# A change to a kernel

A Trainium2 kernel in Tile. Each change is traced through the code before it is run; then its result is given, and at the end why.

## The inputs

The reference program's inputs, by name, type and shape:

~~~text
x: float32 [625, 1024]
src: int32 [20000]
dst: int32 [20000]
edge_type_2: int32 [20000]
L0_gnn_ln_weight: float32 [1024]
L0_gnn_W_rel: float32 [2, 1024, 286]
L0_gnn_W_root: float32 [1024, 286]
L0_gnn_conv_bias: float32 [286]
L0_gnn_wo_weight: float32 [286, 1024]
L0_ffn_rW: float32 [1024, 8]
L0_ffn_rb: float32 [8]
L0_ffn_W1: float32 [8, 1024, 256]
L0_ffn_b1: float32 [8, 256]
L0_ffn_W2: float32 [8, 256, 1024]
L0_ffn_b2: float32 [8, 1024]
L0_ffn_sW1: float32 [2, 1024, 256]
L0_ffn_sb1: float32 [2, 256]
L0_ffn_sW2: float32 [2, 256, 1024]
L0_ffn_sb2: float32 [2, 1024]
~~~

## The kernel

This version passes the check below. Parts that the changes do not touch are left out, as marked.

~~~python
from contextlib import ExitStack
import concourse.bass as bass
import concourse.tile as tile
from concourse import mybir
from concourse._compat import with_exitstack
from concourse.masks import make_identity
F32 = mybir.dt.float32
F16 = mybir.dt.float16
BF16 = mybir.dt.bfloat16
I32 = mybir.dt.int32
I16 = mybir.dt.int16
AF = mybir.ActivationFunctionType
ALU = mybir.AluOpType
AX = mybir.AxisListType
N = 625
D = 1024
# ... lines 17 to 20 left out
NE = 8
NS = 2
TP = 125
NT = N // TP
KD = D // 128
EP = 125
EC = E // EP
WD = 64
NW = 10
ND = NW * WD
SH = 313
PACK = 4096
ROUND = 1.5 * 2.0**23
SLACK = 384
BAND = [
    (max(0, (EP * c - SLACK) >> 11), min(NW - 1, (EP * c + EP - 1 + SLACK) >> 11))
    for c in range(EC)
]
QC = 32
NJ = 11
# ... lines 41 to 47 stand in the diff
FK = 96
NFK = 3
HK = H // 128
LN_EPS = 1e-5
T5_EPS = 1e-6
@with_exitstack
def dense_kernel(
    ctx: ExitStack,
    tc: tile.TileContext,
    x: bass.AP,
    src: bass.AP,
# ... lines 59 to 73 left out
    sW2: bass.AP,
    sb2: bass.AP,
    out: bass.AP,
):
    nc = tc.nc
    const = ctx.enter_context(tc.tile_pool(name="const", bufs=1))
    big = ctx.enter_context(tc.tile_pool(name="big", bufs=1))
    small = ctx.enter_context(tc.tile_pool(name="small", bufs=3))
    rows = ctx.enter_context(tc.tile_pool(name="rows", bufs=3))
    wts = ctx.enter_context(tc.tile_pool(name="wts", bufs=2))
    psum = ctx.enter_context(tc.tile_pool(name="psum", bufs=1, space=bass.MemoryType.PSUM))
    def ps_acc(name):
        return psum.tile([128, 512], F32, tag="acc", name=name, bufs=5)
    def ps_mm(name):
        return psum.tile([128, 512], F32, tag="mm", name=name, bufs=3)
    def bcast_rows(v, parts):
        return bass.AP(tensor=v.tensor, offset=v.offset, ap=[[0, parts], [1, v.shape[0]]])
    src_i = const.tile([EP, EC], I32, name="src_i")
    dst_i = const.tile([EP, EC], I32, name="dst_i")
    ety_i = const.tile([EP, EC], I32, name="ety_i")
    nc.sync.dma_start(src_i, src.rearrange("(p c) -> p c", p=EP))
    nc.scalar.dma_start(dst_i, dst.rearrange("(p c) -> p c", p=EP))
    nc.sync.dma_start(ety_i, edge_type.rearrange("(p c) -> p c", p=EP))
    xh = big.tile([TP, NT, D], F32, name="xh")
    for t in range(NT):
        nc.sync.dma_start(xh[:, t, :], x[t * TP : (t + 1) * TP, :])
# ... lines 100 to 108 left out
    b2x = const.tile([NS + NE, D], F32, name="b2x")
# ... lines 110 to 114 left out
    gbig = gnn.enter_context(tc.tile_pool(name="gbig", bufs=1))
    oneh = gnn.enter_context(tc.tile_pool(name="oneh", bufs=5))
    grow = gnn.enter_context(tc.tile_pool(name="grow", bufs=2))
# ... lines 118 to 121 left out
    wo_t = gbig.tile([FK, NFK, D], F32, name="wo_t")
# ... lines 123 to 125 left out
    experts = [(sW1[i], sW2[i]) for i in range(NS)] + [(W1[i], W2[i]) for i in range(NE)]
    loaded = {}
    def load_expert(i):
        w1 = wts.tile([128, KD, H], F32, tag="w1", name=f"w1_{i}")
        w2 = wts.tile([128, HK, D], F32, tag="w2", name=f"w2_{i}")
# ... lines 131 to 133 left out
    KEYS = R * N
    iota = const.tile([128, KEYS], F16, name="iota")
    nc.gpsimd.iota(iota, pattern=[[1, KEYS]], base=0, channel_multiplier=0,
# ... lines 137 to 140 left out
    nc.gpsimd.iota(lower, pattern=[[1, NE], [-1, NE]], base=0, channel_multiplier=0,
                   allow_small_or_imprecise_dtypes=True)
    nc.vector.tensor_scalar(lower, lower, 0.0, None, op0=ALU.is_gt)
# ... lines 144 to 146 left out
    nc.vector.scalar_tensor_tensor(key, ety_i, float(N), dst_i, op0=ALU.mult, op1=ALU.add)
    def rsqrt(v, scale, eps, name):
        c = small.tile([TP, 4], F32, tag="rsq", name=name)
        nc.vector.tensor_scalar(c[:, 0:1], v, scale, eps, op0=ALU.mult, op1=ALU.add)
        nc.scalar.activation(c[:, 1:2], c[:, 0:1], AF.Sqrt)
        nc.vector.reciprocal(c[:, 2:3], c[:, 1:2])
        nc.vector.scalar_tensor_tensor(c[:, 3:4], c[:, 2:3], c[:, 0:1], c[:, 2:3],
                                       op0=ALU.mult, op1=ALU.mult)
        nc.vector.tensor_scalar(c[:, 3:4], c[:, 3:4], -0.5, 1.5, op0=ALU.mult, op1=ALU.add)
# ... lines 156 to 158 left out
    def layernorm(row, h, name):
        st = small.tile([TP, 2, 6], F32, tag="st", name=name + "s")
        for s in range(2):
            nc.vector.bn_stats(st[:, s, :], row[:, s * 512 : (s + 1) * 512])
# ... lines 163 to 165 left out
        nc.vector.tensor_scalar(h, row, mv[:, 0:1], rstd, op0=ALU.subtract, op1=ALU.mult)
# ... lines 167 to 172 left out
    def norms(t):
        h = rows.tile([TP, D], F32, tag="h", name=f"h_{t}")
        layernorm(xh[:, t, :], h, f"ln1_{t}")
        hn = grow.tile([TP, D], F32, tag="hn", name=f"hn_{t}", bufs=1)
        ss = small.tile([TP, 1], F32, tag="ss", name=f"ss_{t}")
        nc.scalar.activation(hn, h, AF.Square, accum_out=ss)
        r2 = rsqrt(ss, 1.0 / D, T5_EPS, f"t5_{t}")
        nc.scalar.activation(hn, h, AF.Copy, scale=r2)
        nc.vector.tensor_add(xh[:, t, :], xh[:, t, :], h)
        hns[t] = hn
    nT = big.tile([128, KD, N], F32, tag="actT", name="nT")
    def to_columns(t, row, colT, scaled):
        for g in range(2):
            p = ps_mm(f"p_t{g}_{t}")
            pv = p[:, : 4 * TP].rearrange("p (k n) -> p k n", k=4)
            for k in range(4):
                at = (4 * g + k) * 128
                nc.tensor.transpose(pv[:, k, :], row[:, at : at + 128], ident[:TP, :TP])
            o = colT[:, 4 * g : 4 * g + 4, t * TP : (t + 1) * TP]
            if scaled:
                w = vT[:, 4 * g : 4 * g + 4][:, :, None].to_broadcast([128, 4, TP])
# ... lines 194 to 198 left out
    def count_pass(i, between):
        c0, cn = PASSES[i]
        accs = [ps_acc(f"cnt_{i}_{m}") for m in range(NM)]
        for c in range(EC):
            oh_s = oneh.tile([EP, NM * 128], F16, tag="oh_s", name=f"ohs_{i}_{c}")
            nc.vector.tensor_scalar(oh_s, iota[:EP, : NM * 128], srcf[:, c : c + 1], None,
                                    op0=ALU.is_equal)
            oh_k = oneh.tile([EP, 418], F16, tag="oh_k", name=f"ohk_{i}_{c}")
            nc.vector.tensor_scalar(oh_k[:, :cn], iota[:EP, c0 : c0 + cn], key[:, c : c + 1], None,
# ... lines 208 to 220 left out
    rows_of = [min(128, N - 128 * m) for m in range(NM)]
    def project():
        for m in range(NM):
            n = rows_of[m]
            for r in range(R):
                p = ps_mm(f"p_rel_{m}_{r}")
# ... lines 227 to 236 left out
    def aggregate(d, r):
        p = ps_mm(f"p_agg_{d}_{r}")
        at = r * N + d * TP
# ... lines 240 to 243 left out
        inv = small.tile([TP, 2], F32, tag="inv", name=f"inv_{d}_{r}")
        nc.vector.tensor_scalar(inv[:, 0:1], p[:TP, F : F + 1], 1.0, None, op0=ALU.max)
        nc.vector.reciprocal(inv[:, 1:2], inv[:, 0:1])
        nc.vector.scalar_tensor_tensor(agg[:, d, :], p[:TP, :F], inv[:, 1:2], agg[:, d, :],
                                       op0=ALU.mult, op1=ALU.add)
# ... lines 249 to 260 left out
    def output_proj(d):
# ... lines 262 to 267 left out
        for s in range(2):
            cols = slice(s * 512, (s + 1) * 512)
            p = ps_acc(f"p_y_{d}_{s}")
# ... lines 271 to 274 left out
            nc.vector.tensor_add(xh[:, d, cols], xh[:, d, cols], p[:TP, :])
        h2 = rows.tile([TP, D], F32, tag="h", name=f"h2_{d}")
        layernorm(xh[:, d, :], h2, f"ln2_{d}")
        h2s[d] = h2
    def between0(c):
        t, at = divmod(c, EC // NT)
# ... lines 281 to 292 left out
    h2T = big.tile([128, KD, N], F32, tag="actT", name="h2T")
# ... lines 294 to 309 left out
    hid = ctx.enter_context(tc.tile_pool(name="hid", bufs=2))
# ... lines 311 to 313 left out
    wT = const.tile([NS + NE, N], F32, name="wT")
    def route():
        full = [TP, NT, NE, NE]
        other = gates[:, :, None, :].to_broadcast(full)
        own = gates[:, :, :, None].to_broadcast(full)
        above = const.tile(full, F32, name="above")
        equal = const.tile(full, F32, name="equal")
        nc.vector.tensor_tensor(above, other, own, op=ALU.is_gt)
        nc.vector.tensor_tensor(equal, other, own, op=ALU.is_equal)
        nc.vector.tensor_mul(equal, equal, lower[:, None, :, :].to_broadcast(full))
        nc.vector.tensor_add(above, above, equal)
        sel = const.tile([TP, NT, NE], F32, name="sel")
        nc.vector.tensor_reduce(sel, above, axis=AX.X, op=ALU.add)
        nc.vector.tensor_scalar(sel, sel, 1.5, None, op0=ALU.is_lt)
        top = const.tile([TP, NT], F32, name="top")
        nc.vector.tensor_reduce(top, gates, axis=AX.X, op=ALU.max)
        ex = const.tile([TP, NT, NE], F32, name="ex")
        wide = [TP, NT, NE]
        nc.vector.tensor_sub(ex, gates, top[:, :, None].to_broadcast(wide))
# ... lines 333 to 335 left out
        nc.vector.tensor_reduce(tot, ex, axis=AX.X, op=ALU.add)
# ... lines 337 to 339 left out
        nc.vector.tensor_mul(w[:, :, NS:], ex, inv[:, :, None].to_broadcast(wide))
    def output_biases():
# ... lines 342 to 347 left out
        for d in range(NT):
            for s in range(2):
                cols = slice(s * 512, (s + 1) * 512)
                p = ps_acc(f"p_b2_{d}_{s}")
                nc.tensor.matmul(p[:TP, :], wT[:, d * TP : (d + 1) * TP], b2x[:, cols],
                                 start=True, stop=True)
                nc.vector.tensor_add(xh[:, d, cols], xh[:, d, cols], p[:TP, :])
    hTs = {}
    CUTS = ((0, 313), (313, N))
    def expert_in(i):
        w1, _ = loaded[i]
        hT = hid.tile([128, HK, N], F32, tag="hT", name=f"hT_{i}")
        for t in range(HK):
            b = KD + i * HK + t
            for a, z in CUTS:
                p = ps_mm(f"p_h_{i}_{t}_{a}")
# ... lines 364 to 366 left out
                nc.scalar.activation(hT[:, t, a:z], p[:, : z - a], AF.Gelu, bias=vT[:, b : b + 1])
        hTs[i] = hT
    def expert_out(i, store):
        _, w2 = loaded[i]
        for d in range(NT):
            for s in range(2):
                cols = slice(s * 512, (s + 1) * 512)
                p = ps_acc(f"p_o_{i}_{d}_{s}")
# ... lines 375 to 377 left out
                nc.vector.scalar_tensor_tensor(xh[:, d, cols], p[:TP, :], w[:, d, i : i + 1],
                                               xh[:, d, cols], op0=ALU.mult, op1=ALU.add)
                if store:
                    nc.gpsimd.dma_start(out[d * TP : (d + 1) * TP, cols], xh[:, d, cols])
# ... lines 382 to 392 left out
def sparse_kernel(
# ... lines 394 to 397 left out
    src: bass.AP,
# ... lines 399 to 413 left out
    sW2: bass.AP,
    sb2: bass.AP,
    out: bass.AP,
):
    nc = tc.nc
    def pool(stack, name, bufs=1, side="left", **kw):
        return stack.enter_context(tc.tile_pool(name=name, bufs=bufs, side=side,
                                                reuse_waits="tile", **kw))
    const = pool(ctx, "const")
    small = pool(ctx, "small", 3)
    psum = ctx.enter_context(tc.tile_pool(name="psum", bufs=1, space=bass.MemoryType.PSUM))
# ... lines 425 to 432 stand in the diff
        return psum.tile([128, 512], F32, tag="mm", name=name, bufs=3)
    def bcast_rows(v, parts):
        return bass.AP(tensor=v.tensor, offset=v.offset, ap=[[0, parts], [1, v.shape[0]]])
    gnn = ExitStack()
    gbig = pool(gnn, "gbig")
    gsum = pool(gnn, "gsum")
    rows = pool(gnn, "rows", NT)
    grow = pool(gnn, "grow", 2)
    cnts = ExitStack()
    cbig = pool(cnts, "cbig")
    crow = pool(cnts, "crow", 2)
    front = ExitStack()
    fbig = pool(front, "fbig", side="right")
# ... lines 446 to 449 left out
    for name, v, eng in (("ety", edge_type, nc.sync), ("dst", dst, nc.scalar), ("src", src, nc.sync)):
        ti = fbig.tile([EH, 2 * EP], I32, name=f"{name}_i")
# ... lines 452 to 454 left out
    vec = fbig.tile([NV, 128], F32, name="vec")
    lnw = fbig.tile([KD, 128], F32, name="lnw")
    nc.scalar.dma_start(lnw, ln_w.rearrange("(k p) -> k p", p=128))
    xh = gsum.tile([128, NT, D], F32, name="xh")
    wg = fbig.tile([128, KD, R + 1, F], F32, name="wg")
    def load_x(t, n):
        nc.sync.dma_start(xh[:, t : t + n, :], bass.AP(tensor=x.tensor, offset=x.offset + t * TP * D,
                                                       ap=[[D, 128], [TP * D, n], [1, D]]))
# ... lines 463 to 468 left out
    for r in PARTS:
        nc.sync.dma_start(xh[r, NT - 1, :], x[(NT - 1) * TP + r.start : (NT - 1) * TP + r.stop, :])
# ... lines 471 to 474 left out
    KEYS = R * ND
    iota = fbig.tile([128, 128], F16, name="iota")
    nc.gpsimd.iota(iota, pattern=[[1, 128]], base=0, channel_multiplier=0,
                   allow_small_or_imprecise_dtypes=True)
    iotk = fbig.tile([128, KEYS], F16, name="iotk")
    nc.gpsimd.iota(iotk, pattern=[[WD, NW], [ND, R], [1, WD]], base=0, channel_multiplier=0,
# ... lines 481 to 484 left out
        nc.gpsimd.memset(sixteenth[:, t : t + 1], 16.0 ** -t)
    mask = const.tile([TP, NT], I32, name="mask")
    for m in range(NT):
        nc.gpsimd.memset(mask[:, m : m + 1], 15 << 4 * m)
    lower = const.tile([TP, NE, NE], F32, name="lower")
    nc.gpsimd.iota(lower, pattern=[[1, NE], [-1, NE]], base=0, channel_multiplier=0,
                   allow_small_or_imprecise_dtypes=True)
    below = const.tile([TP, TP], F16, name="below")
    nc.gpsimd.iota(below, pattern=[[1, TP]], base=0, channel_multiplier=-1,
                   allow_small_or_imprecise_dtypes=True)
# ... lines 495 to 502 stand in the diff
    nc.gpsimd.memset(kt, 4096.0)
    for half in range(2):
        for i, (step, base) in enumerate(((1, NQ), (2, half), (2, 0))):
            nc.gpsimd.iota(kt[:, i, half * NH2 : (half + 1) * NH2], pattern=[[step, NH2]], base=base,
                           channel_multiplier=0, allow_small_or_imprecise_dtypes=True)
    nc.gpsimd.iota(kt[:, 0, 2 * NH2 :], pattern=[[1, NQ]], base=0, channel_multiplier=0,
                   allow_small_or_imprecise_dtypes=True)
    kq = const.tile([1, 4], F32, name="kq")
    nc.gpsimd.iota(kq, pattern=[[1, 4]], base=0, channel_multiplier=0, allow_small_or_imprecise_dtypes=True)
    nc.vector.memset(onec, 1.0)
# ... lines 513 to 532 left out
    bd = dram.tile([3, NS + NE, D], F32, name="bd")
    nc.gpsimd.dma_start(bd[:, :NS, :], bass.AP(tensor=sb2.tensor, offset=sb2.offset,
                                               ap=[[0, 3], [D, NS], [1, D]]))
    nc.gpsimd.dma_start(bd[:, NS:, :], bass.AP(tensor=b2.tensor, offset=b2.offset,
                                               ap=[[0, 3], [D, NE], [1, D]]))
    b23 = const.tile([3 * QC, D], BF16, name="b23")
    def bias_parts():
        b2x = io.tile([3 * QC, D], F32, tag="io", name="b2x")
# ... lines 541 to 543 left out
        b2h = rt.tile([3 * QC, D], BF16, name="b2h")
        for j in range(3):
            with tc.issue_after(named.ins):
# ... lines 547 to 553 left out
    wo_t = gbig.tile([128, 2, D], F32, name="wo_t")
# ... lines 555 to 559 left out
    SP_, KW_, VV_ = range(3)
    cols = fbig.tile([EP, 3, EC, 2], F16, name="cols")
    def edge_columns():
        rowf = fbig.tile([EH, 2, 2 * EP], F32, name="rowf")
        nc.vector.tensor_copy(rowf[:, 0], rows_i["src"])
        nc.vector.scalar_tensor_tensor(rowf[:, 1], rows_i["ety"], float(ND), rows_i["dst"],
                                       op0=ALU.mult, op1=ALU.add)
# ... lines 567 to 574 left out
        def pairs(v):
            return v.rearrange("p j c -> p c j")[:, :, :, None].to_broadcast(wide)
        with tc.issue_after(table.ins):
            nc.scalar.copy(column(cols[:, KW_]), pairs(pv[:, 1]))
        q = fbig.tile([EP, 3, 2, EH], F32, name="q")
        nc.vector.tensor_scalar(q[:, 0], pv[:, 0], -float(TP // 2), 1.0 / TP, op0=ALU.add, op1=ALU.mult)
        nc.vector.tensor_scalar(q[:, 1], q[:, 0], ROUND, -ROUND, op0=ALU.add, op1=ALU.add)
        nc.vector.scalar_tensor_tensor(q[:, 2], q[:, 1], -float(TP), pv[:, 0], op0=ALU.mult, op1=ALU.add)
        nc.scalar.copy(column(cols[:, SP_]), pairs(q[:, 2]))
        return nc.vector.tensor_scalar(column(cols[:, VV_].bitcast(I16)), pairs(q[:, 1]), 4096.0, 7168.0,
                                       op0=ALU.mult, op1=ALU.add)
    flagf = const.tile([1, 2], F32, name="flagf")
    deg = const.tile([TP, R * NT], F32, name="deg")
    def check():
        p = ps_mm("p_deg")
        nc.tensor.matmul(p[:1, : R * NT], onec[:TP], deg, start=True, stop=True)
        nc.vector.tensor_reduce(flagf[:, 0:1], p[:1, : R * NT], axis=AX.X, op=ALU.add)
        nc.vector.tensor_scalar(flagf[:, 0:1], flagf[:, 0:1], float(E), None, op0=ALU.not_equal)
    def rsqrt(v, eps, name, n=1):
        c = small.tile([TP, 4, NT], F32, tag="rsq", name=name)
# ... lines 595 to 601 stand in the diff
        nc.vector.scalar_tensor_tensor(c[2], c[1], -0.5, c[0], op0=ALU.mult, op1=ALU.mult)
        r = small.tile([TP, NT], F32, tag="rsqo", name=name + "o")[:, :n]
        nc.vector.scalar_tensor_tensor(r, c[2], 1.5, c[0], op0=ALU.add, op1=ALU.mult)
        return r
    def layernorm(row, h, name):
        st = small.tile([TP, 2, 6], F32, tag="st", name=name + "s")
        for s in range(2):
            nc.vector.bn_stats(st[:, s, :], row[:, s * 512 : (s + 1) * 512])
        mv = small.tile([TP, 2], F32, tag="mv", name=name + "m")
        nc.vector.bn_aggr(mv, st.rearrange("p a b -> p (a b)"))
        rstd = rsqrt(mv[:, 1:2], LN_EPS, name + "r")
        nc.vector.tensor_scalar(h, row, mv[:, 0:1], rstd, op0=ALU.subtract, op1=ALU.mult)
# ... lines 614 to 616 left out
        p = ps_mm("p_lnw")
        nc.tensor.transpose(p[:, :KD], lnw, ident[:KD, :KD])
        nc.scalar.copy(lT, p[:, :KD])
    def transpose_vec():
        p = ps_mm("p_vec")
        nc.tensor.transpose(p[:, :NV], vec, ident[:NV, :NV])
        nc.vector.tensor_copy(vT, p[:, :NV])
    hs = {}
    mv = const.tile([TP, NT, 2], F32, name="mv1")
    rstd = const.tile([TP, NT], F32, name="rstd")
    sc2 = const.tile([TP, 2, NT], F32, name="sc2")
# ... lines 628 to 634 stand in the diff
        last = nc.vector.tensor_scalar(neg, mv[:, t, 0:1], -1.0, None, op0=ALU.mult)
        h = rows.tile([TP, D], F32, tag="h", name=f"h_{t}")
# ... lines 637 to 643 stand in the diff
        n = b - a
        var = mv[:, a:b, 1]
        nc.vector.tensor_copy(rstd[:, a:b], rsqrt(var, LN_EPS, f"ln1_{a}", n))
        ms = small.tile([TP, NT], F32, tag="ms", name=f"ms_{a}")
        nc.vector.tensor_mul(ms[:, :n], var, rstd[:, a:b])
        nc.vector.tensor_mul(ms[:, :n], ms[:, :n], rstd[:, a:b])
        r = rsqrt(ms[:, :n], T5_EPS, f"t5_{a}", n)
        nc.vector.tensor_mul(sc2[:, 0, a:b], r, rstd[:, a:b])
        nc.vector.tensor_mul(sc2[:, 1, a:b], sc2[:, 0, a:b], sixteenth[:, a:b])
# ... lines 653 to 659 stand in the diff
            p = ps_mm(f"p_t{g}_{t}")
            pv = p[:, : 4 * TP].rearrange("p (k n) -> p k n", k=4)
            for k in range(4):
                at = (4 * g + k) * 128
                nc.tensor.transpose(pv[:, k, :], row[:, at : at + 128], ident[:TP, :TP])
            o = colT[:, 4 * g : 4 * g + 4, t * TP : (t + 1) * TP]
            if scaled and g:
                v = nc.vector.tensor_mul(o, pv, lT[:, 4:8][:, :, None].to_broadcast([128, 4, TP]))
            elif scaled:
                for k in range(4):
                    a = nc.scalar.activation(o[:, k, :], pv[:, k, :], AF.Copy, scale=lT[:, k : k + 1])
            else:
                nc.scalar.copy(o, pv)
        if scaled and t == 0:
            evicted.extend((a, v))
    CT = cbig.tile([TP, NT, KEYS], BF16, name="CT")
    def count_out(w, acc):
        xi = crow.tile([TP, R * WD], I32, tag="xi", name=f"xi_{w}")
        nc.scalar.activation(xi, acc[:TP, : R * WD], AF.Copy, scale=256.0)
        five = [TP, NT, R * WD]
        ct = crow.tile(five, I32, tag="ct", name=f"ct_{w}")
        nc.vector.tensor_tensor(ct, xi[:, None, :].to_broadcast(five),
                                mask[:, :, None].to_broadcast(five), op=ALU.bitwise_and)
# ... lines 683 to 687 left out
    for c in range(EC):
        if groups and len(groups[-1]) < GROUP and BAND[groups[-1][0]] == BAND[c]:
            groups[-1].append(c)
        else:
            groups.append([c])
    def count_windows(between):
        accs = {}
        for cs in groups:
            c0, g = cs[0], len(cs)
            lo, hi = BAND[c0]
            kn = (hi - lo + 1) * 128
            oh_s = oneh.tile([EP, GROUP, 128], F16, tag="oh_s", name=f"ohs_{c0}")
            oh_k = oneh.tile([EP, GROUP, 256], F16, tag="oh_k", name=f"ohk_{c0}")
            def both(what, n):
                return [EP, g, n // 2, 2], cols[:, what, c0 : c0 + g][:, :, None, :].to_broadcast([EP, g, n // 2, 2])
            def halves(v):
                return v.rearrange("p g (a b) -> p g a b", b=2)
            order = ExitStack()
# ... lines 706 to 712 stand in the diff
            nc.vector.tensor_tensor(os, row[:, None].to_broadcast(shape), key, op=ALU.is_equal)
            nc.vector.tensor_tensor(os, os, both(VV_, 128)[1], op=ALU.mult)
            shape, key = both(KW_, kn)
            row = iotk[:EP, lo * 128 : lo * 128 + kn].rearrange("p (a b) -> p a b", b=2)
            nc.vector.tensor_tensor(halves(oh_k[:, :g, :kn]), row[:, None].to_broadcast(shape), key,
                                    op=ALU.is_equal)
            order.close()
            for i, c in enumerate(cs):
                for w in range(lo, hi + 1):
                    first = c == 0 or BAND[c - 1][1] < w
                    last = c == EC - 1 or BAND[c + 1][0] > w
                    if first:
                        accs[w] = ps_acc(f"cnt_{w}")
                    nc.tensor.matmul(accs[w][:, : R * WD], oh_s[:, i, :],
                                     oh_k[:, i, (w - lo) * 128 : (w - lo + 1) * 128],
                                     start=first, stop=last)
                    if last:
# ... lines 730 to 736 left out
    def project(i):
        r, m = divmod(i, NT)
        r = (r - 1) % (R + 1)
        p = ps_acc(f"p_pr_{m}_{r}")
# ... lines 741 to 743 left out
        if r < R:
            rest = crow.tile([TP, F], F32, tag="rest", name=f"rest_{m}_{r}")
# ... lines 746 to 750 left out
        else:
            nc.vector.scalar_tensor_tensor(agg[:, m, :], p[:TP, :F], sc2[:, 0, m : m + 1], cb,
                                           op0=ALU.mult, op1=ALU.add)
    def aggregate(d, r):
        p = ps_mm(f"p_agg_{d}_{r}")
        at = r * ND + d * TP
# ... lines 757 to 761 left out
        inv = small.tile([TP, 2], F32, tag="inv", name=f"inv_{d}_{r}")
        nc.vector.tensor_scalar(inv[:, 0:1], p[:TP, F : F + 1], 1.0, None, op0=ALU.max)
        nc.vector.reciprocal(inv[:, 1:2], inv[:, 0:1])
        nc.vector.scalar_tensor_tensor(agg[:, d, :], p[:TP, :F], inv[:, 1:2], agg[:, d, :],
                                       op0=ALU.mult, op1=ALU.add)
# ... lines 767 to 790 left out
    def output_proj(d):
        eT = eTs[d]
        ps = [ps_acc(f"p_y_{d}_{s}") for s in range(2)]
# ... lines 794 to 797 left out
        for s in range(2):
            r = slice(s * QC, s * QC + FL)
            nc.tensor.matmul(ps[s][:TP, :], eT[r, 2, :], wo_r[r], start=False, stop=True)
        for s in range(2):
            at = slice(s * 512, (s + 1) * 512)
            nc.vector.tensor_add(xh[:TP, d, at], xh[:TP, d, at], ps[s][:TP, :])
        h2 = rows.tile([TP, D], F32, tag="h", name=f"h2_{d}")
        layernorm(xh[:TP, d, :], h2, f"ln2_{d}")
        h2s[d] = h2
        for g in PARTS:
# ... lines 808 to 815 stand in the diff
        after[c].append((f, args))
    for t, (c0, c1) in enumerate(((0, 3), (4, 9), (13, 19), (16, 22), (20, 26))):
# ... lines 818 to 823 stand in the diff
    at(21, scales, 4, NT)
    for i, c in enumerate((7, 15, 21, 24, 28, *range(34, 72, 8), *range(74, 114, 9))):
        at(c, project, i)
    for t in range(NT):
        at(40 + 16 * t, add_h, t)
    for d, cs in enumerate(((70, 117), (78, 121), (106, 128), (138, 146))):
        for r in range(R):
            at(cs[r], aggregate, d, r)
        at(cs[1], elu, d)
        at(cs[1] + 8, elu_columns, d)
# ... lines 834 to 847 left out
    for s in range(NT + 2):
        if s == 0:
# ... lines 850 to 854 left out
            rt = pool(sh_in, "rt", side="right")
# ... lines 856 to 860 left out
            h2T = shi.tile([128, KD, N], F32, name="h2T")
# ... lines 862 to 870 left out
    w2a = pool(ctx, "w2a").tile([128, NE, HK, D], F32, name="w2a")
    for e in range(NE):
        nc.sync.dma_start(w2a[:, e], W2[e].rearrange("(k p) d -> p k d", p=128))
    CUTS = ((0, 313), (313, N))
    gT = rt.tile([128, 2, TP], F32, name="gT")
    gates = const.tile([TP, NT, NE], F32, name="gates")
    def gate():
        p = ps_mm("p_gate")
        last = NT - 1
        for at in range(2):
            for k in range(KD // (3 * at + 1)):
                for i in range(4):
                    c, t = (2 * i + k, last) if at else (k, i)
# ... lines 884 to 894 left out
    wT = hid.tile([3 * QC, N], BF16, name="wT")
    sel = const.tile([TP, NT, NE], F16, name="sel")
    wide = [TP, NT, NE]
    def route():
        full = [TP, NT, NE, NE]
        other = gates[:, :, None, :].to_broadcast(full)
        own = gates[:, :, :, None].to_broadcast(full)
        nc.vector.tensor_scalar(lower, lower, 0.0, None, op0=ALU.is_gt)
        above = rt.tile(full, F32, name="above")
        equal = rt.tile(full, F32, name="equal")
        nc.vector.tensor_tensor(above, other, own, op=ALU.is_gt)
        nc.vector.tensor_tensor(equal, other, own, op=ALU.is_equal)
        nc.vector.tensor_mul(equal, equal, lower[:, None, :, :].to_broadcast(full))
        nc.vector.tensor_add(above, above, equal)
        cnt = const.tile(wide, F32, name="cnt")
        nc.vector.tensor_reduce(cnt, above, axis=AX.X, op=ALU.add)
        nc.vector.tensor_scalar(sel, cnt, 1.5, None, op0=ALU.is_lt)
        top = const.tile([TP, NT], F32, name="top")
        nc.vector.tensor_reduce(top, gates, axis=AX.X, op=ALU.max)
        ex = const.tile(wide, F32, name="ex")
        nc.vector.tensor_sub(ex, gates, top[:, :, None].to_broadcast(wide))
# ... lines 916 to 918 left out
        nc.vector.tensor_reduce(tot, ex, axis=AX.X, op=ALU.add)
        inv = const.tile([TP, NT], F32, name="tot_inv")
        nc.vector.reciprocal(inv, tot)
        nc.vector.memset(w[:, :, :NS], 1.0)
        nc.vector.tensor_mul(w[:, :, NS:], ex, inv[:, :, None].to_broadcast(wide))
    shT = hid.tile([128, NS, HK, N], F32, name="shT")
    def shared_in(i, t):
        b = KD + i * HK + t
        for a, z in CUTS:
            p = ps_acc(f"p_sh_{i}_{t}_{a}")
            for k in range(KD):
# ... lines 930 to 938 stand in the diff
        ones = const.tile([TP, TP], F16, name="ones")
        nc.vector.memset(ones, 1.0)
        p = ps_mm("p_rank")
        rank = p[:TP, : NT * NE].rearrange("p (t e) -> p t e", t=NT)
        shared_in(0, 0)
        nc.tensor.matmul(p[:TP, : NT * NE], below, sel.rearrange("p t e -> p (t e)"),
                         start=True, stop=False)
        for t in range(NT - 1):
            nc.tensor.matmul(rank[:, t + 1 :, :], ones,
                             sel[:, t][:, None, :].to_broadcast([TP, NT - 1 - t, NE]),
# ... lines 949 to 952 left out
        ti = const.tile([TP, 4, NE], I32, name="ti")
        nc.vector.tensor_scalar(ti[:, 3], q[:TP, :NE], float(QS - 1), None, op0=ALU.add)
# ... lines 955 to 962 left out
        whole, half = (sc[:, 0, i, NE:] for i in range(2))
        end_w, end_h, end_q = (sc[:, 3, i, NE:] for i in range(3))
        base_w, base_h, base_q = (sc[:, 3, i, NE - 1 : 2 * NE - 1] for i in range(3))
        sh = const.tile([TP, 2], I32, name="sh")
        nc.vector.tensor_scalar(sh[:, 0:1], end_h[:, NE - 1 :], 1.0, None, op0=ALU.add)
        nc.vector.tensor_scalar(sh[:, 1:2], sh[:, 0:1], 1, None, op0=ALU.arith_shift_right)
        taken = const.tile([TP, 2], F32, name="taken")
        nc.vector.tensor_copy(taken[:, 0:1], sh[:, 1:2])
        nc.vector.tensor_scalar(taken[:, 1:2], taken[:, 0:1], -128.0, float(NJ * 128), op0=ALU.mult, op1=ALU.add)
        own = const.tile([TP, 5, NE], F32, name="own")
        nc.vector.tensor_scalar(own[:, 0], whole, 128.0, None, op0=ALU.mult)
        nc.vector.scalar_tensor_tensor(own[:, 1], half, float(HS), own[:, 0], op0=ALU.mult, op1=ALU.add)
        nc.vector.scalar_tensor_tensor(own[:, 2], base_q, float(QS), own[:, 1], op0=ALU.mult, op1=ALU.subtract)
        nc.vector.tensor_scalar(own[:, 2], own[:, 2], float(NH2 * 128), None, op0=ALU.add)
        nc.vector.scalar_tensor_tensor(own[:, 3], base_h, float(HS), own[:, 0], op0=ALU.mult, op1=ALU.subtract)
        nc.vector.tensor_scalar(own[:, 4], base_w, 128.0, float(NM2 * 128), op0=ALU.mult, op1=ALU.add)
# ... lines 979 to 981 left out
        nc.vector.tensor_tensor(pos, rank, own[:, 2][:, None, :].to_broadcast(wide), op=ALU.add)
        for i in range(2):
            inside = const.tile(wide, F32, name=f"inside_{i}")
            nc.vector.tensor_tensor(inside, rank, own[:, 1 - i][:, None, :].to_broadcast(wide), op=ALU.is_lt)
            nc.vector.tensor_mul(inside, inside, own[:, 3 + i][:, None, :].to_broadcast(wide))
            nc.vector.tensor_add(pos, pos, inside)
        gone = const.tile(wide, F32, name="gone")
        nc.vector.scalar_tensor_tensor(gone, pos, float(NJ * 128), taken[:, 1:2, None].to_broadcast(wide),
                                       op0=ALU.is_ge, op1=ALU.mult)
        nc.vector.tensor_sub(pos, pos, gone)
        m = const.tile([TP, 2, NT, NE], F32, name="m")
        nc.vector.scalar_tensor_tensor(m[:, 0], pos, -4096.0, sel, op0=ALU.add, op1=ALU.mult)
        nc.vector.tensor_mul(m[:, 1], pos, sel)
        ab = const.tile([TP, 2, NT], F32, name="ab")
        nc.vector.tensor_reduce(ab[:, 0], m[:, 0], axis=AX.X, op=ALU.min)
        nc.vector.tensor_reduce(ab[:, 1], m[:, 1], axis=AX.X, op=ALU.max)
        both_ = [TP, 2, NT, NE]
        nc.vector.tensor_tensor(m, m, ab[:, :, :, None].to_broadcast(both_), op=ALU.is_equal)
        nc.vector.tensor_mul(m, m, w[:, None, :, NS:].to_broadcast(both_))
        nc.vector.tensor_reduce(wab, m, axis=AX.X, op=ALU.add)
# ... lines 1002 to 1015 stand in the diff
        oh = rt.tile([TP, 2, NT, 128], F16, name="oh")
        oj = const.tile([TP, 2, NT, NJ], F16, name="oj")
        q = ps_mm("p_tok")
        for a in range(2):
            nc.vector.tensor_tensor(oh[:, a], it[:, None, :].to_broadcast([TP, NT, 128]),
# ... lines 1021 to 1033 stand in the diff
        ge = const.tile([1, 2, nt, NE], F32, name="ge")
        es = const.tile([1, 2 * nt], F32, name="es")
        for i, end in enumerate((end_w, end_h)):
            nc.vector.tensor_tensor(ge[:, i], end[:1, None, :].to_broadcast([1, nt, NE]),
                                    kt[:, i][:, :, None].to_broadcast([1, nt, NE]), op=ALU.is_le)
        nc.vector.tensor_reduce(es.rearrange("o (a n) -> o a n", a=2), ge, axis=AX.X, op=ALU.add)
        nc.vector.tensor_tensor(kt[:, 2], kt[:, 2], end_h[:1, NE - 1 :].to_broadcast([1, nt]), op=ALU.is_lt)
        nc.vector.tensor_sub(es[:, nt:], es[:, nt:], es[:, :nt])
        nc.vector.tensor_mul(es[:, nt:], es[:, nt:], kt[:, 2])
        nc.vector.tensor_add(es[:, :nt], es[:, :nt], es[:, nt:])
        gq = const.tile([1, 4, NE], F32, name="gq")
        nc.vector.tensor_tensor(gq, end_q[:1, None, :].to_broadcast([1, 4, NE]),
# ... lines 1046 to 1057 stand in the diff
        nc.vector.tensor_scalar(w[:, :, NS:], w[:, :, NS:], float(NS), None, op0=ALU.mult)
        NW_ = NS + NE
        part = rt.tile([TP, NT, 3 * QC], F32, name="part")
        nc.vector.memset(part, 0.0)
        near = const.tile([TP, NT, NW_], BF16, name="near")
        for i in range(3):
            nc.vector.tensor_copy(near, w)
            for j in range(3):
                at = j * QC + i * NW_
                nc.vector.tensor_copy(part[:, :, at : at + NW_], near)
            if i < 2:
                nc.vector.tensor_sub(w, w, near)
        for a, b in ((0, 3), (3, NT)):
            p = ps_mm(f"p_wT_{a}")
            for d in range(a, b):
                nc.tensor.transpose(p[: 3 * QC, (d - a) * TP : (d - a + 1) * TP], part[:, d, :],
# ... lines 1074 to 1077 left out
    named = slots()
# ... lines 1079 to 1084 left out
    hjT = mid.tile([128, NJ, HK, 128], F32, name="hjT")
    xts = ExitStack()
    xt = pool(xts, "xt", 2, side="right")
    _, e_of = nc.values_load_multi_w_load_instructions(
        ej, engines=[mybir.EngineType.PE, mybir.EngineType.Activation], min_val=0, max_val=NE - 1,
        skip_runtime_bounds_check_because="a count of eight ends at most, cut to seven")
    def parts(j):
        if j < NH2:
            return (0, HS, e_of[j]), (HS, 128, e_of[NH2 + j])
        if j < NM2:
            return [(QS * i, QS * (i + 1), e_of[nt + i]) for i in range(4)]
        return ((0, 128, e_of[NH2 + j - 1]),)
    xsT, p_hs, w1m = {}, {}, {}
    def fetch(j):
        xs = io.tile([128, D], F32, tag="io", name=f"xs_{j}")
        nc.gpsimd.indirect_dma_start(
            out=xs, out_offset=None, in_=h2d,
            in_offset=bass.IndirectOffsetOnAxis(ap=tok[:, j : j + 1], axis=0))
        t_ = xt.tile([128, KD, 128], F32, tag="xsT", name=f"xsT_{j}")
        for g in range(2):
            p = ps_acc(f"p_x{g}_{j}")
# ... lines 1106 to 1115 left out
        for jj, a, e in copies.get(j, ()):
            w1m[jj, a] = xt.tile([128, 1, KD, H], F32, tag="w1m", bufs=3, name=f"w1m_{jj}_{a}")
            with tc.issue_after(copied.ins):
# ... lines 1119 to 1131 left out
    def expert_mid(j):
# ... lines 1133 to 1135 left out
        for t in range(HK):
            for a, b, e in parts(j):
                nc.scalar.activation(hjT[:, j, t, a:b], p[:, t * 128 + a : t * 128 + b], AF.Gelu,
                                     bias=bT[:, bass.ds(e, 1), t])
    whole = range(NM2, NJ)
    tiles = (*whole[:3], 0, whole[3], 1, whole[4], 2, *whole[5:], NH2)
    copies = {}
    for i, (j, a, e) in zip((1, 3, 5, 6, 8, 9), ((j, a, e) for j in tiles for a, _, e in parts(j)[1:])):
        copies[tiles[i]] = [(j, a, e)]
    for s in range(NJ + 2):
        if s < NJ:
            fetch(tiles[s])
        if 0 <= s - 1 < NJ:
            expert_in(tiles[s - 1])
        if 0 <= s - 2 < NJ:
            expert_mid(tiles[s - 2])
    xts.close()
    in_w.close()
# ... lines 1154 to 1181 stand in the diff
            at = slice(s * 512, (s + 1) * 512)
            p = ps_acc(f"p_yj_{j}_{s}")
            for k in range(HK):
                for a, b, e in parts(j):
# ... lines 1186 to 1200 stand in the diff
        with ExitStack() as order:
            if added:
                order.enter_context(tc.issue_after(added[-1].ins))
# ... lines 1204 to 1210 stand in the diff
    banks = 0
    for d in range(NT):
        if d == LATE:
            for i in range(d, NT):
                add_experts(i)
        own = slice(d * TP, (d + 1) * TP)
        for at in ((0, 512), (512, D)) if d < NT - 1 else ((0, 512), (512, 768), (768, D)):
            n = at[1] - at[0]
            at = slice(*at)
            p = (ps_mm if banks % 8 > 4 else ps_acc)(f"p_o_{d}_{at.start}")
            banks += 1
            with tc.issue_after(made.ins):
                for i in range(NS):
                    for k in range(HK):
                        nc.tensor.matmul(p[:TP, :n], shT[:, i, k, own], sw2[:, i, k, at],
                                         start=(i == 0 and k == 0), stop=False)
                nc.tensor.matmul(p[:TP, :n], wT[:, own], b23[:, at], start=False, stop=True)
            add(x1[:, d, at], p[:TP, :n], 1.0 / NS, x1[:, d, at])
# ... lines 1229 to 1232 left out
        if d < NT - 1:
            store(d, slice(0, D))
def gnn_ffn_kernel(tc, *args):
    nc = tc.nc
    with tc.tile_pool(name="flags", bufs=1) as flags:
        flag = flags.tile([1, 1], I32, name="flag")
# ... lines 1239 to 1242 left out
_INS = [
    "x", "src", "dst", "edge_type_2", "L0_gnn_ln_weight", "L0_gnn_W_rel", "L0_gnn_W_root",
# ... lines 1245 to 1247 left out
_OUTS = [((N, D), "float32")]
def kernel(**inputs):
# ... lines 1250 to 1256 left out
    for name in _INS:
        a = _np.ascontiguousarray(inputs[name])
        arrays[f"in_{name}_dram"] = a
        args.append(nc.dram_tensor(f"in_{name}_dram", a.shape, _mybir.dt.from_np(a.dtype), kind="ExternalInput").ap())
    for i, (shape, dtype) in enumerate(_OUTS):
        dt = _mybir.dt.from_np(_np.dtype(dtype))
        args.append(nc.dram_tensor(f"out_{i}_dram", shape, dt, kind="ExternalOutput").ap())
# ... lines 1264 to 1267 left out
~~~

## The check

Each version is built for the chip and then run in the instruction-level simulator with its race detector on. The run must end, and the outputs must be finite and agree with the reference within bounds. A version can fail by a data race, a semaphore race, a deadlock, NaN or inf, wrong values, a read of memory that it has not written, or a refusal by the build. The simulator fills memory that was never written with NaN and refuses most reads of bytes that still belong to an earlier tile. Tile gives a tile its slot at its first write; tiles of one tag take their slots in the order in which the code first writes them, while other ready work may be reordered; a deadlock over slots is found when the kernel is built.

## Change 1, to the kernel above

~~~diff
--- before.py
+++ after.py
@@ -41,7 +41,7 @@
 NH2 = 3
 NM2 = NH2 + 1
 NQ = NJ - NM2
-NA = NM2 + 1
+YB = 1024
 HS = 64
 QS = 32
 NM = 5
@@ -425,8 +425,7 @@
     dram = ctx.enter_context(tc.tile_pool(name="dram", bufs=1, space=bass.MemoryType.DRAM))
     h2d = dram.tile([N, D], F32, name="h2d")
     x1d = dram.tile([N, D], F32, name="x1d")
-    ya = dram.tile([NA * 128, D], F32, name="ya")
-    yb = dram.tile([(NJ - NA) * 128, D], F32, name="yb")
+    yt = dram.tile([2 * YB, D], F32, name="yt")
     def ps_acc(name):
         return psum.tile([128, 512], F32, tag="acc", name=name, bufs=5)
     def ps_mm(name):
@@ -495,8 +494,8 @@
     it = const.tile([TP, 128], F16, name="it")
     nc.gpsimd.iota(it, pattern=[[1, 128]], base=0, channel_multiplier=0,
                    allow_small_or_imprecise_dtypes=True)
-    tid = const.tile([TP, NT], F16, name="tid")
-    nc.gpsimd.iota(tid, pattern=[[TP, NT]], base=0, channel_multiplier=1,
+    tid = const.tile([TP, 2, NT], F16, name="tid")
+    nc.gpsimd.iota(tid, pattern=[[YB, 2], [TP, NT]], base=1, channel_multiplier=1,
                    allow_small_or_imprecise_dtypes=True)
     nt = 2 * NH2 + NQ
     kt = const.tile([1, 3, nt], F32, name="kt")
@@ -595,7 +594,7 @@
         c = [c[:, i, :n] for i in range(4)]
         with ExitStack() as order:
             if n == 2:
-                order.enter_context(tc.issue_after(evicted[0].ins))
+                order.enter_context(tc.issue_after(second[1].ins))
             nc.scalar.activation(c[3], v, AF.Sqrt, bias=epsc[eps])
         nc.vector.reciprocal(c[0], c[3])
         nc.vector.scalar_tensor_tensor(c[1], v, eps, c[0], op0=ALU.add, op1=ALU.mult)
@@ -628,7 +627,7 @@
     def stats(t):
         st = small.tile([TP, 2, 6], F32, tag="st", name=f"st_{t}")
         for s in range(2):
-            with tc.issue_after((evicted[1] if t else behind).ins):
+            with tc.issue_after((second[0] if t > 1 else evicted[1] if t else behind).ins):
                 nc.vector.bn_stats(st[:, s, :], xh[:TP, t, s * 512 : (s + 1) * 512])
         nc.vector.bn_aggr(mv[:, t, :], st.rearrange("p a b -> p (a b)"))
         neg = small.tile([TP, 1], F32, tag="neg", name=f"neg_{t}")
@@ -637,7 +636,9 @@
         with ExitStack() as order:
             if t == 1:
                 order.enter_context(tc.issue_after(evicted[0].ins))
-            nc.scalar.activation(h, xh[:TP, t, :], AF.Identity, bias=neg)
+            moved = nc.scalar.activation(h, xh[:TP, t, :], AF.Identity, bias=neg)
+        if t == 1:
+            second.extend((last, moved))
         hs[t] = h
         return last
     def scales(a, b):
@@ -653,7 +654,7 @@
     def add_h(t):
         nc.vector.scalar_tensor_tensor(xh[:TP, t, :], hs[t], rstd[:, t : t + 1], xh[:TP, t, :],
                                        op0=ALU.mult, op1=ALU.add)
-    evicted = []
+    evicted, second = [], []
     nT = fbig.tile([128, KD, N], F32, name="nT")
     def to_columns(t, row, colT, scaled):
         for g in range(2):
@@ -706,7 +707,7 @@
             if c0 == 0:
                 order.enter_context(tc.issue_after(ahead.ins))
             elif c0 == 2 * GROUP:
-                order.enter_context(tc.issue_after(evicted[1].ins))
+                order.enter_context(tc.issue_after(second[0].ins))
             shape, key = both(SP_, 128)
             row = iota[:EP].rearrange("p (a b) -> p a b", b=2)
             os = halves(oh_s[:, :g, :])
@@ -808,8 +809,14 @@
             at = slice(d * TP + g.start, d * TP + g.stop)
             nc.gpsimd.dma_start(h2d[at, :], h2[g, :])
             nc.gpsimd.dma_start(x1d[at, :], xh[g, d, :])
+    def warm(n):
+        for _ in range(n):
+            nc.tensor.matmul(scrap[:, :128], iota, iota, start=True, stop=True)
+    scrap = ps_acc("scrap")
+    warm(24)
     behind = edge_columns()
     transpose_lnw()
+    warm(40)
     ahead = stats(0)
     after = {c: [] for c in range(EC)}
     def at(c, f, *args):
@@ -818,6 +825,13 @@
         if t:
             at(c0, stats, t)
         at(c1, to_columns, t, None, nT, True)
+    zero = fbig.tile([128, D], F32, name="zero")
+    def clear():
+        nc.gpsimd.memset(zero, 0.0)
+        for a in range(2):
+            to = bass.AP(tensor=yt.tensor, offset=yt.offset + (a * YB + 1) * D, ap=[[D, 128], [128 * D, NT], [1, D]])
+            nc.sync.dma_start(to, zero[:, None, :].to_broadcast([128, NT, D]))
+    at(50, clear)
     at(30, transpose_vec)
     at(6, scales, 0, 2)
     at(18, scales, 2, 4)
@@ -930,9 +944,9 @@
                 nc.tensor.matmul(p[:, : z - a], sw1[:, i, k, t * 128 : (t + 1) * 128],
                                  h2T[:, k, a:z], start=(k == 0), stop=(k == KD - 1))
             nc.scalar.activation(shT[:, i, t, a:z], p[:, : z - a], AF.Gelu, bias=vT[:, b : b + 1])
-    idx = const.tile([TP, 2, 2, NT], I32, name="idx")
     wab = const.tile([TP, 2, NT], F32, name="wab")
     tok = const.tile([128, NJ], I32, name="tok")
+    row = const.tile([128, NJ], I32, name="row")
     ej = const.tile([1, nt + 4], I32, name="ej")
     def slots():
         nc.vector.tensor_scalar(below, below, 0.0, None, op0=ALU.is_gt)
@@ -1002,14 +1016,17 @@
         nc.vector.tensor_scalar(ab[:, 0], ab[:, 0], 4096.0, None, op0=ALU.add)
         full = const.tile([TP, 2, NT], I32, name="full")
         nc.vector.tensor_copy(full, ab)
-        nc.vector.tensor_scalar(ab, ab, float(NJ * 128 - 1), None, op0=ALU.min)
-        low = const.tile([TP, 2, NT], F32, name="low")
-        nc.vector.tensor_scalar(low, ab, float(NA * 128), 4096.0, op0=ALU.is_lt, op1=ALU.mult)
-        nc.vector.scalar_tensor_tensor(idx[:, 1], ab, -float(NA * 128), low, op0=ALU.add, op1=ALU.add)
-        nc.vector.tensor_copy(idx[:, 0], ab)
         col = const.tile([TP, 2, NT], I32, name="col")
         nc.vector.tensor_scalar(col, full, 7, None, op0=ALU.arith_shift_right)
         nc.vector.tensor_scalar(full, full, 127, None, op0=ALU.bitwise_and)
+        over = const.tile([TP, 5], F32, name="over")
+        nc.vector.tensor_tensor(over[:, 0:1], end_w[:, NE - 1 :], taken[:, 0:1], op=ALU.add)
+        nc.vector.tensor_scalar(over[:, 0:1], over[:, 0:1], NQ + NH2 + 0.5, None, op0=ALU.is_gt)
+        nc.vector.tensor_scalar(over[:, 1:2], end_h[:, NE - 1 :], 2 * NH2 + 0.5, None, op0=ALU.is_gt)
+        nc.vector.tensor_scalar(over[:, 2:3], end_q[:, NE - 1 :], 4.5, None, op0=ALU.is_gt)
+        nc.vector.tensor_reduce(over[:, 3:4], over[:, :3], axis=AX.X, op=ALU.add)
+        nc.vector.tensor_scalar(over[:, 4:5], over[:, 3:4], 0.5, None, op0=ALU.is_lt)
+        nc.vector.tensor_scalar(tid, tid, over[:, 4:5], None, op0=ALU.mult)
         pc = const.tile([TP, 2, 2, NT], F16, name="pc")
         nc.vector.tensor_copy(pc[:, 0], full)
         nc.vector.tensor_copy(pc[:, 1], col)
@@ -1021,13 +1038,18 @@
                                     pc[:, 0, a][:, :, None].to_broadcast([TP, NT, 128]), op=ALU.is_equal)
             nc.vector.tensor_tensor(oj[:, a], it[:, None, :NJ].to_broadcast([TP, NT, NJ]),
                                     pc[:, 1, a][:, :, None].to_broadcast([TP, NT, NJ]), op=ALU.is_equal)
-            nc.vector.tensor_mul(oj[:, a], oj[:, a], tid[:, :, None].to_broadcast([TP, NT, NJ]))
+            nc.vector.tensor_mul(oj[:, a], oj[:, a], tid[:, a, :, None].to_broadcast([TP, NT, NJ]))
         shared_in(0, 1)
         for a in range(2):
             for t in range(NT):
                 nc.tensor.matmul(q[:, :NJ], oh[:, a, t], oj[:, a, t],
                                  start=(a == 0 and t == 0), stop=(a == 1 and t == NT - 1))
-        named = nc.vector.tensor_scalar(tok, q[:, :NJ], float(N - 1), None, op0=ALU.min)
+        t = rt.tile([128, 2, NJ], F32, name="t")
+        nc.vector.tensor_scalar(t[:, 0], q[:, :NJ], float(YB), float(YB), op0=ALU.is_ge, op1=ALU.mult)
+        nc.vector.scalar_tensor_tensor(t[:, 1], q[:, :NJ], -1.0, t[:, 0], op0=ALU.add, op1=ALU.subtract)
+        named = nc.vector.tensor_scalar(tok, t[:, 1], 0.0, float(N - 1), op0=ALU.max, op1=ALU.min)
+        nc.vector.tensor_scalar(t[:, 0], q[:, :NJ], 0.5, 4.0 * YB, op0=ALU.is_lt, op1=ALU.mult)
+        nc.vector.tensor_tensor(row, t[:, 0], q[:, :NJ], op=ALU.add)
         for at in (0, NH2):
             k = kt[:, 0, at : at + NH2]
             nc.vector.tensor_tensor(k, k, taken[:1, 0:1].to_broadcast([1, NH2]), op=ALU.subtract)
@@ -1046,12 +1068,7 @@
                                 kq[:, :, None].to_broadcast([1, 4, NE]), op=ALU.is_le)
         nc.vector.tensor_reduce(es[:, nt : nt + 4], gq, axis=AX.X, op=ALU.add)
         nc.vector.tensor_scalar(ej, es[:, : nt + 4], float(NE - 1), None, op0=ALU.min)
-        over = const.tile([1, 3], F32, name="over")
-        nc.vector.tensor_tensor(over[:, 0:1], end_w[:1, NE - 1 :], taken[:1, 0:1], op=ALU.add)
-        nc.vector.tensor_scalar(over[:, 0:1], over[:, 0:1], NQ + NH2 + 0.5, None, op0=ALU.is_gt)
-        nc.vector.tensor_scalar(over[:, 1:2], end_h[:1, NE - 1 :], 2 * NH2 + 0.5, None, op0=ALU.is_gt)
-        nc.vector.tensor_scalar(over[:, 2:3], end_q[:1, NE - 1 :], 4.5, None, op0=ALU.is_gt)
-        nc.vector.tensor_reduce(flagf[:, 1:2], over, axis=AX.X, op=ALU.add)
+        nc.vector.tensor_copy(flagf[:, 1:2], over[:1, 3:4])
         nc.vector.tensor_tensor(flag, flagf[:, 0:1], flagf[:, 1:2], op=ALU.add)
         return named
     def weights_T():
@@ -1154,28 +1171,19 @@
     late = pool(ctx, "late", side="right")
     sw2 = late.tile([128, NS, HK, D], F32, name="sw2")
     for i in range(NS):
-        nc.gpsimd.dma_start(sw2[:, i], sW2[i].rearrange("(k p) d -> p k d", p=128))
+        nc.sync.dma_start(sw2[:, i], sW2[i].rearrange("(k p) d -> p k d", p=128))
     x1 = late.tile([TP, NT, D], F32, name="x1")
     for t in range(NT):
-        nc.gpsimd.dma_start(x1[:, t, :], x1d[t * TP : (t + 1) * TP, :])
+        nc.sync.dma_start(x1[:, t, :], x1d[t * TP : (t + 1) * TP, :])
     gat = pool(ctx, "gat", 15, side="right")
-    gs = {}
-    def gather(part, src):
-        for d in range(NT):
-            for a in range(2):
-                if part == 0:
-                    gs[d, a] = gat.tile([128, D], F32, tag="y", name=f"g_{d}_{a}")[:TP]
-                nc.gpsimd.indirect_dma_start(
-                    out=gs[d, a], out_offset=None, in_=src,
-                    in_offset=bass.IndirectOffsetOnAxis(ap=idx[:, part, a, d : d + 1], axis=0),
-                    bounds_check=src.shape[0] - 1, oob_is_err=False)
-    ORDER = (*whole[:1], *range(NM2), *whole[1:])
+    ORDER = (*whole[:3], *range(NM2), *whole[3:])
     w2m = {}
     for j in ORDER:
         for a, _, e in parts(j)[1:]:
             for k in range(HK):
                 w2m[j, a, k] = gat.tile([128, D], F32, tag="y", name=f"w2m_{j}_{a}_{k}")
                 nc.scalar.copy(w2m[j, a, k][:, None, :], w2a[:, bass.ds(e, 1), k, :])
+    sent = []
     for n, j in enumerate(ORDER):
         y = gat.tile([128, D], F32, tag="y", name=f"ys_{j}")
         for s in range(2):
@@ -1186,15 +1194,21 @@
                     made = nc.tensor.matmul(p[a:b], hjT[:, j, k, a:b],
                                      w2m[j, a, k][:, at] if a else w2a[:, bass.ds(e, 1), k, at],
                                      start=(k == 0), stop=(k == HK - 1))
-            if s or n < NA - 1:
+            if s or n < 4:
                 nc.vector.tensor_copy(y[:, at], p)
             else:
                 nc.scalar.copy(y[:, at], p)
-        first = n < NA
-        nc.sync.dma_start((ya if first else yb)[(j - (0 if first else NA)) * 128 :][:128], y)
-        if n == NA - 1:
-            gather(0, ya)
-    gather(1, yb)
+        sent.append(nc.gpsimd.indirect_dma_start(
+            out=yt, out_offset=bass.IndirectOffsetOnAxis(ap=row[:, j : j + 1], axis=0), in_=y, in_offset=None,
+            bounds_check=2 * YB - 1, oob_is_err=False))
+        for s in sent[:-1]:
+            tc.declare_no_dep(sent[-1].ins, s.ins, reason="rows of different slots")
+    gs = {}
+    for d in range(NT):
+        for a in range(2):
+            at = a * YB + 1 + d * TP
+            gs[d, a] = gat.tile([128, D], F32, tag="y", name=f"g_{d}_{a}")
+            nc.sync.dma_start(gs[d, a], yt[at : at + 128, :])
     LATE = 2
     added = []
     def add(*args):
@@ -1204,7 +1218,7 @@
             added.append(nc.vector.scalar_tensor_tensor(*args, op0=ALU.mult, op1=ALU.add))
     def add_experts(d):
         for a in range(2):
-            add(x1[:, d, :], gs[d, a], wab[:, a, d : d + 1], x1[:, d, :])
+            add(x1[:, d, :], gs[d, a][:TP], wab[:, a, d : d + 1], x1[:, d, :])
     def store(d, at):
         for g, eng in zip(PARTS, (nc.sync, nc.scalar)):
             eng.dma_start(out[d * TP + g.start : d * TP + g.stop, at], x1[g, d, at])
~~~

### Trace

1. The hunks in order.
- `NA` becomes `YB = 1024`. DRAM `ya`, `yb` become `yt` [2048, D].
- `tid` grows to [TP, 2, NT], F16, base 1.
- `rsqrt`, `stats`, `count_windows`: ordering anchors move to a new list `second`.
- `warm` and `scrap`: 64 PE matmuls into one "acc" bank.
- `zero` [128, D] in `fbig`; `clear` writes parts of `yt`.
- `idx` becomes `row` [128, NJ].
- `slots`: `over` moves up and masks `tid`; `tok` and `row` come from `q`.
- `sw2`, `x1` loads go to the sync queue.
- Gathers become indirect scatters into `yt` with pairwise `declare_no_dep`, then plain loads of `gs`.
- `add_experts` slices `[:TP]`.

2. `tid` values are 1 + p + 1024a + 125t. The first is 1, the last of a=0 is 1+124+500 = 625, and a=1 runs 1025 to 1649. F16 holds integers exactly to 2048, so every id is exact. No value equals 0 or 1024, so an empty slot and the choice of a are both decodable.

3. `issue_after(second[1].ins)` in `rsqrt`: is the list filled? Only calls with n == 2 read it, that is `scales` at 6 and 18. `stats(1)` is registered at 4 and runs `second.extend((last, moved))`. `moved` is on ScalarE, as is the Sqrt; `last` is on VectorE, as are `bn_stats` and `is_equal`. `stats(2)` is at 13, after 4. Engines match the edges.

4. `elif c0 == 2 * GROUP` now reads `second[0]` while tracing a group. `GROUP` is left out. With GROUP 2, c0 = 4 would come before `stats(1)` is traced; with 3 or 4 (c0 = 6 or 8), chunk 4 is already behind. The band changes first at c = 13 (125·13 + 508 = 2133 ≥ 2048), so groups before that start at multiples of GROUP. The printed lines do not settle GROUP; this remains a small risk.

5. Do the new edges form a cycle? Group 2·GROUP waits for `last` of `stats(1)`, which waits for `evicted[1]`, the VectorE eviction of `to_columns(0)` at 3. That needs transposes of `hs[0]`, `nT` and `lT`, none made by the later group. `moved` waits for `evicted[0]` and `neg`. The chain runs one way.

6. `warm`: `nc.tensor.matmul(scrap[:, :128], iota, iota, start=True, stop=True)`. `iota` is [128, 128] F16, written by the GpSimd iota above. Output is 128 fp32 columns, one bank. Matmuls start and complete in program order on PE, as the Trainium skill states under PSUM, so repeated overwrites are ordered. `scrap` occupies one of five acc slots and has no reader; its last access is the 40th matmul of the second call, which waits on no later acc tile. It is freed.

7. `clear`: offset `(a * YB + 1) * D`, ap `[[D,128],[128*D,NT],[1,D]]` covers rows 1..640 and 1025..1664. The source `zero[:, None, :]` broadcasts to [128, 5, D], matching; the GpSimd memset fills it first. A repeated source element is legal. The space of 4 KiB in `fbig` cannot be totalled, since many tiles are not printed.

8. `over` in `slots`: `end_w[:, NE - 1 :]`, `taken[:, 0:1]` are all TP partitions; `own` and `sh` already use these at full height. Columns 0..2 are written before the reduce to column 3, then column 4. `tid` is multiplied by 1 or 0 through a [TP,1] fp32 scalar. The later `flagf[:, 1:2]` copy reads `over[:1, 3:4]`, the same sum as before. Removed `idx` and the clamp of `ab` have no printed reader left, and `full` was copied before the clamp.

9. Decode, with sample numbers. q = 1 (a=0, token 0): t0 = 0, t1 = 0, tok 0, row 1. q = 1649: t0 = 1024, t1 = 1648 − 1024 = 624, tok 624, row 1649. q = 0: t1 = −1, clipped to 0; then t0 = 4096, row 4096. Each VectorE instruction has at most one PSUM input. The second write of `t[:, 0]` follows the read by `t[:, 1]`, tracked by Tile. The local `t` rebinds only after the token loop. `row` in `slots` is never assigned there, so it is the const tile.

10. Scatter: `bounds_check=2 * YB - 1, oob_is_err=False`. Row 4096 exceeds 2047 and is skipped. Valid rows are unique, since each (a, token) has one slot; the Trainium skill's DMA page requires unique indices within one scatter. Does dropping dependencies between scatters race? Across slot tiles the rows are also distinct, so no bytes are written twice. Whether the detector resolves indirect rows or takes all of `yt` is not shown; the declaration names precisely this independence.

11. Does a scatter still follow `clear`, and a load still follow every scatter? `clear` writes through `yt.tensor`, and the declaration covers only pairs in `sent`. The loads `yt[at : at + 128, :]` are undeclared, so their reads after writes likely stand. How the access history treats a writer after a removed pair is not printed; nothing printed removes the wait.

12. Loads: a=0, d=0 rows 1..128; d=2 rows 251..378; last a=1, d=4 rows 1525..1652. All lie within the cleared 1..640 and 1025..1664, so rows 626..628 past the last token are zeros. With overflow every row is skipped and zeros are read. Unwritten rows 0 and 641..1024 are never loaded.

13. Slots of tag "y", 15. The `w2m` tiles come first, in ORDER (0, 1, 2, then 3's three), then eleven `ys`, then ten `gs`. `H`, from which HK is computed, is left out. The order of the `w2m` tiles still matches their use. A `ys` slot frees on its scatter, which waits on `clear` and `row`, not on `gs`. Ten `gs` fit together after the scatters, so the chain advances. The former interleaving of `gs` with `ys` is gone, which eases it.

14. Queues: `sw2` and `x1` are fp32 to fp32, so the sync queue needs no cast. `x1d` is read after its tracked GpSimd-queue writes. `gs` loads wait on scatters, and no scatter needs a later sync transfer. `add` takes `gs[d, a][:TP]` with `wab[:, a, d : d + 1]`, the matching choice a.

15. Weighing: no printed line produces a failure. The riskiest new access is the set of unordered scatters into `yt`, closed by `row` being distinct for each (a, token) together with the loads' own dependencies. Residual risks are the detector's view of those scatters, GROUP, and `fbig` space. The forecast is a pass.

Verdict before the run: it passes the check (chance of passing: 72 in 100).

### Result

The version passed the check. It also gave the right result on a Trainium2 chip.

## Why change 1 passed

A near version produced NaN or inf:

~~~text
NonfiniteError: yt_72 has 3072 nan elements, 2.34375%
~~~

From that version to this one:

~~~diff
--- before.py
+++ after.py
@@ -826,4 +826,11 @@
             at(c0, stats, t)
         at(c1, to_columns, t, None, nT, True)
+    zero = fbig.tile([128, D], F32, name="zero")
+    def clear():
+        nc.gpsimd.memset(zero, 0.0)
+        for a in range(2):
+            to = bass.AP(tensor=yt.tensor, offset=yt.offset + (a * YB + 1) * D, ap=[[D, 128], [128 * D, NT], [1, D]])
+            nc.sync.dma_start(to, zero[:, None, :].to_broadcast([128, NT, D]))
+    at(50, clear)
     at(30, transpose_vec)
     at(6, scales, 0, 2)
@@ -1013,4 +1020,12 @@
         nc.vector.tensor_scalar(col, full, 7, None, op0=ALU.arith_shift_right)
         nc.vector.tensor_scalar(full, full, 127, None, op0=ALU.bitwise_and)
+        over = const.tile([TP, 5], F32, name="over")
+        nc.vector.tensor_tensor(over[:, 0:1], end_w[:, NE - 1 :], taken[:, 0:1], op=ALU.add)
+        nc.vector.tensor_scalar(over[:, 0:1], over[:, 0:1], NQ + NH2 + 0.5, None, op0=ALU.is_gt)
+        nc.vector.tensor_scalar(over[:, 1:2], end_h[:, NE - 1 :], 2 * NH2 + 0.5, None, op0=ALU.is_gt)
+        nc.vector.tensor_scalar(over[:, 2:3], end_q[:, NE - 1 :], 4.5, None, op0=ALU.is_gt)
+        nc.vector.tensor_reduce(over[:, 3:4], over[:, :3], axis=AX.X, op=ALU.add)
+        nc.vector.tensor_scalar(over[:, 4:5], over[:, 3:4], 0.5, None, op0=ALU.is_lt)
+        nc.vector.tensor_scalar(tid, tid, over[:, 4:5], None, op0=ALU.mult)
         pc = const.tile([TP, 2, 2, NT], F16, name="pc")
         nc.vector.tensor_copy(pc[:, 0], full)
@@ -1054,10 +1069,5 @@
         nc.vector.tensor_reduce(es[:, nt : nt + 4], gq, axis=AX.X, op=ALU.add)
         nc.vector.tensor_scalar(ej, es[:, : nt + 4], float(NE - 1), None, op0=ALU.min)
-        over = const.tile([1, 3], F32, name="over")
-        nc.vector.tensor_tensor(over[:, 0:1], end_w[:1, NE - 1 :], taken[:1, 0:1], op=ALU.add)
-        nc.vector.tensor_scalar(over[:, 0:1], over[:, 0:1], NQ + NH2 + 0.5, None, op0=ALU.is_gt)
-        nc.vector.tensor_scalar(over[:, 1:2], end_h[:1, NE - 1 :], 2 * NH2 + 0.5, None, op0=ALU.is_gt)
-        nc.vector.tensor_scalar(over[:, 2:3], end_q[:1, NE - 1 :], 4.5, None, op0=ALU.is_gt)
-        nc.vector.tensor_reduce(flagf[:, 1:2], over, axis=AX.X, op=ALU.add)
+        nc.vector.tensor_copy(flagf[:, 1:2], over[:1, 3:4])
         nc.vector.tensor_tensor(flag, flagf[:, 0:1], flagf[:, 1:2], op=ALU.add)
         return named
~~~

The place most easily broken is the set of plain loads that replaced the gathers. Each reads 128 rows, `yt[at : at + 128, :]`, while a block holds 125 tokens. Tokens of one choice occupy rows 1 to 625, or 1025 to 1649.

For d = 0 to 3 the three extra rows belong to the next block. For d = 4 the loads cover 501 to 628 and 1525 to 1652, so 626 to 628 and 1650 to 1652 receive no scatter.

The line that keeps this right is `nc.sync.dma_start(to, zero[:, None, :].to_broadcast([128, NT, D]))`. It zeros rows 1 to 640 and 1025 to 1664 after `nc.gpsimd.memset(zero, 0.0)`.

The near version lacks `clear`. It also lacks the mask of `tid` by `over[:, 4:5]`, which multiplies by 1 unless the slots overflow and writes no row of `yt`. Its message counts 3072 NaN elements, 2.34375% of 131072: 3 of 128 rows of 1024. That fits one of the two d = 4 loads; the message does not say which. The deciding rule, from the stated check, is that memory never written holds NaN.

`gs[d, a][:TP]` would have kept those rows out of the sum, but the load itself was refused. The near version on a chip: not run.

The trace in hindsight. Step 12 decided it: it took the d = 4 loads past the last token and found those rows inside the cleared range. Step 15 named the unordered scatters as riskiest instead; the near run failed on the three extra rows.

Step 8 is false in "`own` and `sh` already use these at full height": `own` reads `whole`, `half` and the `base_` slices, and `sh` reads only `end_h`. Neither reads `end_w` or `taken`; `taken` is declared `[TP, 2]`.

The pass settles, for this check, the doubts of steps 4, 7, 10 and 11: `GROUP`, `fbig` space, the detector's view of declared pairs, and the kept waits. Steps 4, 7 and 13 rested on left-out lines.

To carry over. When gathers of exact rows become block loads of 128 rows over 125 used ones, check who writes the rows past the last token, even if later code slices them off.
